# A change to a kernel

A Trainium2 kernel in raw Bass for eight cores. Each change is traced through the code before it is run; then its result is given, and at the end why.

## The inputs

From the reference program:

~~~python
kernel_name = 'mk_seq_preln_d1_jaxref_1024_43f8e2'
~~~

The reference program's inputs, by name, type and shape, before any split over the cores:

~~~text
L0_attn_x: float32 [8, 2048, 1024]
L0_attn_Wq: float32 [8, 16, 1024, 64]
L0_attn_bq: float32 [8, 16, 64]
L0_attn_Wk: float32 [8, 16, 1024, 64]
L0_attn_bk: float32 [8, 16, 64]
L0_attn_Wv: float32 [8, 16, 1024, 64]
L0_attn_bv: float32 [8, 16, 64]
L0_attn_Wo: float32 [8, 1024, 1024]
L0_attn_bo: float32 [8, 1024]
L0_attn_ln1_s: float32 [8, 1024]
L0_attn_ln1_b: float32 [8, 1024]
L0_attn_W1: float32 [8, 1024, 4096]
L0_attn_b1: float32 [8, 4096]
L0_attn_W2: float32 [8, 4096, 1024]
L0_attn_b2: float32 [8, 1024]
L0_attn_ln2_s: float32 [8, 1024]
L0_attn_ln2_b: float32 [8, 1024]
L0_ffn_norm_g: float32 [1024]
L0_ffn_norm_b: float32 [1024]
L0_ffn_slot_g: float32 [1024]
L0_ffn_slot_b: float32 [1024]
L0_ffn_scale: float32 [1]
L0_ffn_slot_embeds: float32 [16, 64, 1024]
L0_ffn_Wg: float32 [16, 1024, 2048]
L0_ffn_bg: float32 [16, 2048]
L0_ffn_Wu: float32 [16, 1024, 2048]
L0_ffn_bu: float32 [16, 2048]
L0_ffn_Wd: float32 [16, 2048, 1024]
L0_ffn_bd: float32 [16, 1024]
~~~

## The kernel

This version passes the check below. Parts that the changes do not touch are left out, as marked.

~~~python
import numpy as np
import concourse.bass as bass
import concourse.mybir as mybir
from concourse.bass_utils import run_bass_kernel_spmd
from contextlib import ExitStack
F32 = mybir.dt.float32
BF16 = mybir.dt.bfloat16
AF = mybir.ActivationFunctionType
ALU = mybir.AluOpType
AX = mybir.AxisListType
P, D, S = 128, 1024, 2048
DC, FC, NSUB = 8, 32, 8
NT, T = 4, 512
NEXP, SLOT, ES = 16, 64, 1024
# ... lines 15 to 17 left out
NSLOT = 12
EBLK = 384
ESLOT = 8
BCOLS = 104
B_BQ, B_BK, B_BV, B_BO, B_B1, B_B2 = 0, 8, 16, 24, 32, 64
B_L1S, B_L1B, B_L2S, B_L2B = 72, 80, 88, 96
C_SK, C_SKV, C_SUMK, C_SUMKV, C_KV = 0, 32, 64, 72, 80
# ... lines 25 to 35 stand in the diff
DOWN = ([(c, t) for c in range(DC) for t in (0, 1)],
        [(c, t) for c in range(6) for t in (2, 3)] + [(6, 2), (7, 2), (6, 3), (7, 3)],
        [(c, t) for t in (2, 3) for c in range(DC)])
def layer_units(i):
    for c, t in KVQ:
        for kind in "kvq":
            yield kind, i, c, t
    for t in range(NT):
# ... lines 44 to 56 left out
_in = {}
for _u, _x in enumerate(UNITS):
# ... lines 59 to 66 left out
for _x in UNITS:
    _kind = "o" if _x[0] == "d" else _x[0]
# ... lines 69 to 72 left out
        for j, kind in ((1, "k"), (2, "v"), (0, "q")):
# ... lines 74 to 88 left out
LAST = 2 * NSUB
# ... lines 90 to 95 left out
def tile_no(n, t):
    if n >= LAST:
        return 4 * LAST + 2 + END_TILES.index((n, t))
    return 4 * n + t + (4 if n < 0 else 2)
# ... lines 100 to 129 left out
for _n in range(1, LAST + 1):
    _kind, _i = ("o", (_n - 1) // 2) if _n % 2 else ("d", _n // 2 - 1)
    for _t in range(NT):
# ... lines 133 to 141 left out
        if _n < LAST or _t < 2:
            _prev = max(_prev + 8, later(AT[(_kind, _i, 7, _t)] + summed(_n), 24))
# ... lines 144 to 146 left out
        _list.sort(key=lambda x: pair_no(*x))
S0 = next(u for u in ROWS if ROWS[u] == (LAST, 0))
# ... lines 149 to 221 stand in the diff
    wblk = nc.dram_tensor("wblk", [NSUB * NBLK, P, 1024], F32, kind="ExternalInput").ap()
    bblob = nc.dram_tensor("bblob", [P, NSUB * BCOLS], F32, kind="ExternalInput").ap()
    ident = nc.dram_tensor("ident", [P, P], F32, kind="ExternalInput").ap()
# ... lines 225 to 234 stand in the diff
        CONSTS = st.enter_context(nc.sbuf_tensor("consts", [P, 112], F32))
        IDENTB = st.enter_context(nc.sbuf_tensor("identb", [P, P], BF16))
        IDENTF = st.enter_context(nc.sbuf_tensor("identf", [P, P], F32))
        FCONST = st.enter_context(nc.sbuf_tensor("fconst", [P, 48], F32))
        XB = st.enter_context(nc.sbuf_tensor("xb", [P, DC * S], BF16))
        H = st.enter_context(nc.sbuf_tensor("h", [P, DC * S], F32))
        RING = st.enter_context(nc.sbuf_tensor("ring", [P, NSLOT * 1024], BF16))
        YB = st.enter_context(nc.sbuf_tensor("yb", [P, 4 * T], F32))
        SQ = st.enter_context(nc.sbuf_tensor("sq", [P, 4 * T], BF16))
        XP = st.enter_context(nc.sbuf_tensor("xp", [P, 2 * T], BF16))
        R = st.enter_context(nc.sbuf_tensor("rstd", [P, T], F32))
        MR = st.enter_context(nc.sbuf_tensor("mrstd", [P, T], F32))
        BIAS = st.enter_context(nc.sbuf_tensor("bias", [P, NSUB * BCOLS], F32))
        ONES = st.enter_context(nc.sbuf_tensor("ones", [P, P], BF16))
# ... lines 249 to 254 stand in the diff
            return CONSTS[:, c:c + 1]
        ST3 = STREAM.ap().rearrange("p (c s) -> p c s", c=DC)
        def mm(te, out, w, x, start, stop):
            return te.matmul(out, w, x, start=start, stop=stop, skip_group_check=True)
        ld_se, ld_b, ld_id, ld_fc, st_se = sem("ld_se"), sem("ld_b"), sem("ld_id"), sem("ld_fc"), sem("st_se")
        ld_x = [sem(f"ld_x{t}") for t in range(NT)]
# ... lines 261 to 268 stand in the diff
        a_g, v_r, a_sqp, v_xp, a_h = sem("a_g"), sem("v_r"), sem("a_sqp"), sem("v_xp"), sem("a_h")
        a_row, v_row, v_app, a_xb, v_aff = sem("a_row"), sem("v_row"), sem("v_app"), sem("a_xb"), sem("v_aff")
        a_x0, v_x0, a_xn = sem("a_x0"), sem("v_x0"), sem("a_xn")
        p_m, p_blk = sem("p_m"), sem("p_blk")
        v_x, a_x, v_mx, a_e, v_es, v_t, a_t = (sem("v_x"), sem("a_x"), sem("v_mx"), sem("a_e"), sem("v_es"),
                                               sem("v_t"), sem("a_t"))
        v_s, a_s, v_mb, a_f, v_fs, v_c = sem("v_s"), sem("a_s"), sem("v_mb"), sem("a_f"), sem("v_fs"), sem("v_c")
        a_gl, v_gu, v_gt, a_eo, v_y = sem("a_gl"), sem("v_gu"), sem("v_gt"), sem("a_eo"), sem("v_y")
# ... lines 277 to 296 left out
        def xb(c, t):
            return XB[:, c * S + t * T: c * S + (t + 1) * T]
        def sums(t, j):
            return XBF3[:, 4 * j:4 * j + 4, t * 256:(t + 1) * 256].rearrange("p (c h) s -> p c h s", h=2)
        def quarters(x):
            return x.rearrange("p c (h s) -> p c h s", h=2)
# ... lines 303 to 316 stand in the diff
            return bank.ap().bitcast(BF16)[:, 0:1024]
# ... lines 318 to 326 stand in the diff
                if x[1] < 12:
                    return a_x, x[1] + 1
                return (a_x, 13 + (x[1] - 12) // 2) if x[1] % 2 else (v_x, (x[1] - 12) // 2 + 1)
            if kind == "a":
                return a_e, 4 * x[1] + x[2] + 1
# ... lines 332 to 338 stand in the diff
                return v_c, x[1] + 1
            if kind in "gu":
                return (a_gl if kind == "g" else v_gu), 4 * x[1] + x[2] + 1
# ... lines 342 to 354 stand in the diff
            return two(SQ, pair_no(n, t, p) % 2)
        def xp_sum(n, t, p):
# ... lines 357 to 359 left out
            return XP[:, (k % 2) * T:(k % 2 + 1) * T].unsqueeze(1)
# ... lines 361 to 365 left out
        def msq_bank(t):
            return PB[4 + 2 * (t % 2)]
        def mean_bank(t):
            return PB[5 + 2 * (t % 2)]
        XI3 = ximg.rearrange("p (c s) -> p c s", c=DC)
# ... lines 371 to 406 stand in the diff
            for b in range(len(BLOCKS)):
                if b >= NSLOT:
                    gp.wait_ge(p_u, DONE[b - NSLOT] + 1)
# ... lines 410 to 415 stand in the diff
                te.wait_ge(v_xp, 4 * r + 4)
                te.wait_ge(v_row, 2 * BANK_TILE[r] + 2)
                mm(te, msq_bank(t)[:, 0:T], ONES[:], XP[:, T:2 * T], True, True)
                mm(te, mean_bank(t)[:, 0:T], ONES[:], XP[:, 0:T], True, True).then_inc(p_stat, 4)
# ... lines 420 to 422 left out
            if p == 0 and tile_no(n, t) >= 2:
                te.wait_ge(v_row, 2 * BANK_TILE[tile_no(n, t)] + 2)
# ... lines 425 to 431 left out
        def pe_layers(te):
# ... lines 433 to 442 left out
            for u in range(NU):
# ... lines 444 to 483 left out
                else:
                    for q in range(4):
                        alone = i == NSUB - 1 and t >= 2
                        w = block((kind, i, t if alone else t - t % 2, c, q), alone or t % 2 == 0)
                        for j in range(8):
# ... lines 489 to 493 left out
                            last = mm(te, bank, w[:, j * P:(j + 1) * P], h1(fc, t), fc == 0, fc == FC - 1)
# ... lines 495 to 505 left out
        def pe_experts(te):
            te.wait_ge(v_id, 1)
            def free(x):
                for b in BEFORE[x]:
                    kind = b[0]
                    if kind == "n":
                        te.wait_ge(v_row, 2 * tile_no(LAST + 1, b[1]) + 2)
# ... lines 513 to 516 left out
            for x in PARTS:
                kind = x[0]
                if x == ("x", 8):
# ... lines 520 to 528 stand in the diff
                    k = x[1]
                    te.wait_ge(a_xn, 8 * (k // 4) + 8)
                    for dc in range(DC):
                        last = te.transpose(half_bf(bank, dc), XB[:, dc * S + k * P: dc * S + (k + 1) * P], IDENTB[:])
                elif kind == "a":
                    _, eb, t = x
                    if eb == 0 and t == 0:
                        te.wait_ge(ld_s2, 16)
                    for dc in range(DC):
                        last = mm(te, bank[:, 0:T], HBF[:, HB_SE + dc * ES + eb * P: HB_SE + dc * ES + (eb + 1) * P],
                                  xb(dc, t), dc == 0, dc == DC - 1)
                elif kind == "t":
                    _, eb, h = x
                    te.wait_ge(v_es, 3 * eb + 3)
                    for k in range(8):
# ... lines 544 to 558 stand in the diff
                        last = mm(te, bank[:, 0:T], XB[:, dc * S + k * P: dc * S + (k + 1) * P],
                                  HBF[:, HB_SE + dc * ES + h * T: HB_SE + dc * ES + (h + 1) * T], dc == 0, dc == DC - 1)
                elif kind == "c":
                    k = x[1]
                    te.wait_ge(v_fs, 3 * k + 3)
                    for p in range(8):
                        last = te.transpose(half_bf(bank, p), e_tokens(k)[:, p * P:(p + 1) * P], IDENTB[:])
# ... lines 566 to 574 stand in the diff
                            te.wait_ge(ld_e[b % ESLOT], 16 * (b // ESLOT + 1))
                        for k in range(4):
                            for e in range(2):
                                o = RB_SL + (4 * hf + k) * ES + (2 * p + e) * SLOT
                                last = mm(te, bank[e * SLOT:(e + 1) * SLOT, 0:T], RING[:, o:o + SLOT],
# ... lines 580 to 622 stand in the diff
                ac.wait_ge(v_x0, 8 * t + 2 * p + 2)
            elif n > 0:
                ac.wait_ge(v_r, residual_no(n, t, p) + 1)
            if summed(n):
# ... lines 627 to 629 left out
                if p == 1:
                    ac.wait_ge(p_stat, 4 * tile_no(n, 0))
                if add_no(n, t, p) >= 2:
                    ac.wait_ge(v_ss, add_no(n, t, p) - 1)
# ... lines 634 to 646 left out
        def act_rstd(ac, n, t):
            r = tile_no(n, t)
            ac.wait_ge(v_row, 2 * r + 1)
            if n == LAST + 1:
                ac.activation(R[:], R[:], AF.Ln, bias=ccol(C_EPS2), scale=1.0 + EPS_TOP).then_inc(a_row, 1)
            else:
                ac.activation(R[:], R[:], AF.Ln, bias=ccol(C_EPST if n <= 0 else C_EPSS)).then_inc(a_row, 1)
            ac.wait_ge(a_row, 3 * r + 2)
            ac.activation(R[:], R[:], AF.Exp, scale=-0.5).then_inc(a_row, 1)
        def act_xb(ac, n, t, c):
            ac.wait_ge(v_app, 4 * tile_no(n, t) + 2 * (c // 4) + 2)
            src = tile_of(n, t, c, c + 1)
            if n < 0:
                o = 16384 + c * ES + t * T
                if c == 0 and t == 0:
                    ac.wait_ge(v_sg, 2)
# ... lines 663 to 668 stand in the diff
                ac.activation(XB3[:, c:c + 1, t * T:(t + 1) * T], src, AF.Identity, bias=bcol(i, b + c),
                              scale=bcol(i, s + c)).then_inc(a_xb, 1)
        def act_x0(ac, t, c):
# ... lines 672 to 674 left out
            ac.activation(x, x, AF.Identity, bias=bcol(NSUB - 1, B_L2B + c)).then_inc(a_x0, 1)
        def act_xn(ac, t, c):
            if c == 0:
                ac.wait_ge(v_x0, (16, 16, 24, 32)[t])
            ac.wait_ge(v_app, 4 * tile_no(LAST + 1, t) + 2 * (c // 4) + 2)
            tmp = TMP3 if t == 2 else YB4
            ac.activation(halves(XB3[:, c:c + 1, t * T:(t + 1) * T]), tmp[:, c % 4:c % 4 + 1], AF.Identity,
                          bias=FCONST[:, FC_NB + c:FC_NB + c + 1],
# ... lines 683 to 787 left out
        def act_experts(ac):
# ... lines 789 to 803 left out
            act_rstd(ac, LAST + 1, 3)
            for k in range(8, 12):
# ... lines 806 to 813 stand in the diff
                    eb = x[1]
                    ac.wait_ge(v_mx, 5 * eb + 5)
                    if eb >= 2:
                        ac.wait_ge(p_m, PART[("t", eb - 2, 1)] + 1)
                    for t in range(NT):
                        ac.activation(e_slots(eb)[:, t * T:(t + 1) * T], PB[BANK[("a", eb, t)]][:, 0:T], AF.Exp,
                                      bias=ccol(C_NM + eb % 2),
# ... lines 821 to 854 stand in the diff
                ve.wait_ge(v_x0, 8 * t + 2 * p + 2)
            if (n, t) == (LAST + 1, 2):
                ve.wait_ge(v_x0, 24)
            elif k >= 2:
                ve.wait_ge(p_stat, k - 1)
            ve.tensor_tensor(xp_sum(n, t, p), tile_of(n, t, 2 * p, 2 * p + 1),
                             tile_of(n, t, 2 * p + 1, 2 * p + 2), ALU.add).then_inc(v_xp, 1)
        def dve_sum(ve, n, t, p):
            if p == 1:
                ve.tensor_tensor(sums(t, 0), quarters(xpair(t, 0)), quarters(xpair(t, 1)), ALU.add).then_inc(v_xs, 1)
            elif p > 1:
                ve.wait_ge(v_xs, xs_no(n, t, p - 1) + 1)
                ve.tensor_tensor(sums(t, 0), sums(t, 0), quarters(xpair(t, p)), ALU.add).then_inc(v_xs, 1)
# ... lines 868 to 939 left out
        def dve_att(ve, i, c, hf):
# ... lines 941 to 944 left out
            ve.scalar_tensor_tensor(HBF[:, c * S + hf * 1024: c * S + hf * 1024 + 1024],
                                    hcols(H_QF[c % 3] + 1024 * hf, 1024), ccol(C_KV + c),
                                    hcols(H_Z + 1024 * hf, 1024), ALU.mult, ALU.mult).then_inc(v_att, 1)
        def dve_layers(ve):
            ve.memset(ccol(C_EPST), EPS_TOP)
            ve.memset(ccol(C_EPSS), EPS_SUB)
            ve.memset(ccol(C_EPS2), EPS_TOP * EPS_TOP)
            ve.memset(ONES[:], 1.0 / D).then_inc(v_one, 1)
            ve.wait_ge(ld_fc, 16)
            ve.tensor_scalar(CONSTS[:, C_SG:C_SG + 8], FCONST[:, FC_SG:FC_SG + 8], FCONST[:, FC_SCALE:FC_SCALE + 1],
                             None, ALU.mult).then_inc(v_sg, 1)
            ve.tensor_scalar(CONSTS[:, C_SB:C_SB + 8], FCONST[:, FC_SB:FC_SB + 8], FCONST[:, FC_SCALE:FC_SCALE + 1],
# ... lines 957 to 962 stand in the diff
            for k, (n, t) in enumerate(FIRST):
                if k + 1 < len(FIRST):
# ... lines 965 to 975 left out
            for u in range(NU):
# ... lines 977 to 979 left out
                if kind == "k":
                    ve.wait_ge(a_k, NTH[x] + 1)
                    ve.scalar_tensor_tensor(hcols(H_E1), hcols(H_E1), 1.0, hcols(H_R1), ALU.min, ALU.add,
                                            accum_out=ccol(C_SK + 4 * c + t)).then_inc(v_kf, 1)
                elif kind == "v":
                    ve.wait_ge(p_u, u + 1)
                    ve.wait_ge(v_kf, NTH[x] + 1)
                    ve.scalar_tensor_tensor(hcols(H_R1), hcols(H_E1), 1.0, bank, ALU.mult, ALU.mult,
                                            accum_out=ccol(C_SKV + 4 * c + t)).then_inc(v_v, 1)
# ... lines 989 to 1059 left out
        def dve_experts(ve):
# ... lines 1061 to 1072 left out
            def scale_slots(eb):
                ve.wait_ge(a_e, 4 * eb + 4)
                ve.reduce_sum(ccol(C_S1 + eb % 2), CONSTS[:, C_SM + 4 * (eb % 2):C_SM + 4 * (eb % 2) + 4],
                              axis=AX.X).then_inc(v_es, 1)
                ve.wait_ge(v_es, 3 * eb + 1)
                ve.reciprocal(ccol(C_RS + eb % 2), ccol(C_S1 + eb % 2)).then_inc(v_es, 1)
                ve.wait_ge(v_es, 3 * eb + 2)
# ... lines 1080 to 1098 stand in the diff
                    ve.tensor_copy(HBF[:, o:o + D], eight(bank)).then_inc(v_x, 1)
                elif kind == "a":
                    _, eb, t = x
                    ve.wait_ge(p_m, m + 1)
# ... lines 1103 to 1141 stand in the diff
                    ve.wait_ge(a_gl, n + 1)
                    if n >= 4:
                        ve.wait_ge(p_m, PART[("r", x[1] - 1, x[2] // 2)] + 1)
                    ve.tensor_tensor(SQ[:, x[2] * T:(x[2] + 1) * T], (MR if n % 2 else R)[:], bank[:, 0:T],
                                     ALU.mult).then_inc(v_gu, 1)
                elif kind == "r":
                    _, p, h = x
                    ve.wait_ge(p_m, m + 1)
                    ve.tensor_copy(YBB[:, h * 1024:(h + 1) * 1024], eight(bank)).then_inc(v_gt, 1)
                elif kind == "y":
                    _, n, c, t = x
# ... lines 1153 to 1159 stand in the diff
            pe_experts(te)
        def scalar(ac):
# ... lines 1162 to 1184 left out
def prep_blobs(inp):
    f32 = np.float32
    blobs = {}
# ... lines 1188 to 1197 left out
    for i in range(NSUB):
# ... lines 1199 to 1206 left out
        img[:, B_L1B:B_L1B + 8] = _colimg(np.asarray(inp["L0_attn_ln1_b"][i], f32))
        img[:, B_L2S:B_L2S + 8] = _colimg(np.asarray(inp["L0_attn_ln2_s"][i], f32))
        img[:, B_L2B:B_L2B + 8] = _colimg(np.asarray(inp["L0_attn_ln2_b"][i], f32))
        bs.append(img)
    blobs["bblob"] = np.concatenate(bs, axis=1)
    blobs["ident"] = np.eye(P, dtype=f32)
    se = np.asarray(inp["L0_ffn_slot_embeds"], f32).reshape(ES, D)
# ... lines 1214 to 1225 stand in the diff
    fcb[:, FC_NG:FC_NG + 8] = _colimg(np.asarray(inp["L0_ffn_norm_g"], f32))
    fcb[:, FC_NB:FC_NB + 8] = _colimg(np.asarray(inp["L0_ffn_norm_b"], f32))
# ... lines 1228 to 1241 stand in the diff
    blobs = prep_blobs(inputs)
    nc = build_nc()
    in_maps = []
    for c in range(8):
        m = dict(blobs)
        m["ximg"] = _img_fm(np.ascontiguousarray(x[c]))
        in_maps.append(m)
# ... lines 1249 to 1254 left out
~~~

## The check

Each version is built for the chip and then run in the instruction-level simulator with its race detector on. The run must end, and the outputs must be finite and agree with the reference within bounds. A version can fail by a data race, a semaphore race, a deadlock, NaN or inf, wrong values, a read of memory that it has not written, or a refusal by the build. The simulator fills memory that was never written with NaN and refuses most reads of bytes that still belong to an earlier tile.

## Change 1, to the kernel above

~~~diff
--- before.py
+++ after.py
@@ -25,11 +25,12 @@
 C_EPST, C_EPSS, C_EPS2 = 88, 89, 90
 C_SG, C_SB = 91, 99
 C_MX, C_NM, C_SM, C_S1, C_RS = 0, 8, 16, 24, 26
-C_MXB, C_NMB, C_SMB, C_S1B, C_RSB = 32, 36, 40, 44, 46
-FC_NG, FC_NB, FC_SG, FC_SB, FC_SCALE = 0, 8, 16, 24, 32
+C_MXB, C_NMB, C_SMB, C_S1B, C_RSB = 32, 40, 44, 52, 56
+FC_NG, FC_NB, FC_SG, FC_SB, FC_SCALE, FC_M1, FC_M2 = 0, 8, 16, 24, 32, 40, 41
 H_Z, H_E0, H_R0, H_E1, H_R1 = 12288, 14336, 14848, 15360, 15872
 H_QF = (8192, 10240, 6144)
-HB_DT, HB_EO, HB_SE, HB_XT, HB_EW = 0, 0, 8192, 16384, 16384
+HB_EO, HB_DT, HB_SE, HB_XT, HB_EW = 0, 4096, 8192, 16384, 16384
+EMOVE = 192
 RB_SL, RB_E = 0, 8192
 KVQ = [(0, 0), (0, 1), (1, 0), (1, 1), (2, 0), (2, 1), (0, 2), (1, 2), (2, 2), (0, 3), (1, 3), (2, 3)]
 KVQ += [(c, t) for c in range(3, DC) for t in range(NT)]
@@ -149,73 +150,88 @@
 S2 = AT[("d", NSUB - 1, 0, 2)]
 S3 = AT[("d", NSUB - 1, 0, 3)]
 GROUPS = ((0, 1, 2, 3), (4, 5, 6), (7,))
+YS = [("y", n, c, t) for n in range(2) for t in range(NT) for c in range(DC)]
+YS += [("y", 2, 4 * q + c, t) for q in range(2) for t in range(NT) for c in range(4)]
+YAT = {6: (0, 5, 5, 4, 5, 5, 4, 4), 7: (4, 6, 6, 6, 5, 5, 8, 8)}
+def beside(p):
+    at = [[] for _ in range(8)]
+    if p < 4:
+        e1, e2 = 2 * p + 1, 2 * p + 2
+        if p > 0:
+            at[0] += [("t", 2 * p, 0), ("t", 2 * p, 1)]
+            at[1] += [("s", 2 * p, 0), ("s", 2 * p, 1)]
+        at[1] += [("a", e1, 0)]
+        at[2] += [("a", e1, t) for t in (1, 2, 3)]
+        at[3] += [("t", e1, 0), ("t", e1, 1), ("r", p, 1), ("s", e1, 0), ("s", e1, 1)]
+        for j in range(4):
+            at[4 + j] += [("a", e2, j)] if p < 3 else [("b", j, 0), ("b", j, 1)]
+        return at
+    if p == 4:
+        order = (("c0", "c1", "b4"), ("c2", "c3", "b5"), ("c4", "b6"), ("c5", "c6"), ("b7",), ("b8",), ("b9",), ("b10",))
+    elif p == 5:
+        order = (("c7", "c8", "b11"), ("c9", "c10", "b12"), ("c11", "b13"), ("c12", "c13"), ("b14",), ("b15",), (), ())
+    else:
+        order = (("c14", "c15"),) if p == 6 else ()
+    for j, names in enumerate(order):
+        for name in names:
+            k = int(name[1:])
+            at[j] += [("c", k)] if name[0] == "c" else [("b", k, 0), ("b", k, 1)]
+    if p >= 6:
+        for j in range(8):
+            k = 32 * (p - 6) + sum(YAT[p][:j])
+            at[j] += YS[k:k + YAT[p][j]]
+    at[3].append(("r", p, 1))
+    return at
 def expert_units():
     for k in range(12):
         yield "x", k
     for t in range(3):
         yield "a", 0, t
-    for k in range(12, 16):
+    for k in (12, 13):
         yield "x", k
-    for eb in range(8):
-        for t in range(3 if eb == 0 else 0, NT):
-            yield "a", eb, t
-        if eb > 0:
-            yield "t", eb - 1, 0
-            yield "t", eb - 1, 1
-        if eb == 4:
-            for dc in range(DC):
-                yield "s", 0, dc
-    for h in range(2):
-        yield "b", 0, h
-    for h in range(2):
-        yield "t", 7, h
-    for dc in range(DC):
-        yield "s", 1, dc
-    ys = [("y", n, c, t) for n in range(2) for t in range(NT) for c in range(DC)]
-    done = 0
+    yield "a", 0, 3
+    for k in (14, 15):
+        yield "x", k
+    for kind in "ts":
+        for h in range(2):
+            yield kind, 0, h
     for p in range(NEXP // 2):
-        for j in range(4):
-            yield "g", p, j
-            yield "u", p, j
-            if j == 2:
-                yield "r", p, 0
-            if p < 4:
-                k = 4 * p + j + 1
-                if k < 16:
-                    yield "b", k, 0
-                    yield "b", k, 1
-                yield "c", k - 1
-            for _ in range({4: 4, 5: 4, 7: 8}.get(p, 0)):
-                yield ys[done]
-                done += 1
-        yield "r", p, 1
-        yield "w", p
-    for t in range(NT):
-        for c in range(DC):
-            yield "y", 2, c, t
+        at = beside(p)
+        for j in range(8):
+            if j < 4:
+                yield "g", p, j
+                yield "u", p, j
+                if j == 2:
+                    yield "r", p, 0
+            else:
+                yield "w", p, (j - 4) // 2, j % 2
+            yield from at[j]
+    yield from YS[80:]
 PARTS = list(expert_units())
-PART = {x: k for k, x in enumerate(PARTS)}
+PART = {x: k for k, x in enumerate(x for x in PARTS if x[0] != "w" or x[3] == 1)}
 BANK = {}
 BEFORE = {}
 _in = {0: UNITS[NU - 4], 1: UNITS[NU - 3], 2: UNITS[NU - 2], 3: UNITS[NU - 1],
        4: ("n", 2), 5: ("n", 2), 6: ("n", 3), 7: ("n", 3)}
 _in.update({UBANK[_u]: UNITS[_u] for _u in range(NU - 4, NU)})
-_turn = {"main": 0, "six": 0}
+_turn = 0
 for _x in PARTS:
-    if _x[0] == "x" and _x[1] >= 12:
-        BANK[_x] = (3, 4, 5, 3)[_x[1] - 12]
-    elif _x[0] in "as":
-        BANK[_x] = _turn["six"] % 6
-        _turn["six"] += 1
-    elif _x[0] in "xbguy":
-        BANK[_x] = _turn["main"] % 4
-        _turn["main"] += 1
+    _kind = _x[0]
+    if _kind == "x":
+        BANK[_x] = _x[1] % 4 if _x[1] < 12 else 4 + _x[1] % 2
+    elif _kind == "a":
+        BANK[_x] = _x[2]
+    elif _kind == "b":
+        BANK[_x] = 2 * (_x[1] % 2) + _x[2]
+    elif _kind == "y":
+        BANK[_x] = _turn % 4
+        _turn += 1
     else:
-        BANK[_x] = {"t": 6 + _x[-1], "c": 4, "r": 5, "w": 6}[_x[0]]
-    BEFORE[_x] = [_in[BANK[_x]]] + ([_in[7]] if _x[0] == "w" else [])
+        BANK[_x] = {"g": 4, "u": 5, "t": 6 + _x[-1], "s": 6 + _x[-1], "r": 6 + _x[-1], "c": 6 + _x[1] % 2,
+                    "w": 6 + _x[2] if _kind == "w" else 0}[_kind]
+    BEFORE[_x] = [] if _kind == "w" and _x[3] == 1 else [_in[BANK[_x]]]
     _in[BANK[_x]] = _x
-    if _x[0] == "w":
-        _in[7] = _x
+YNO = {_x: k for k, _x in enumerate(x for x in PARTS if x[0] == "y")}
 def build_nc():
     nc = bass.Bass("TRN2", target_bir_lowering=False)
     ximg = nc.dram_tensor("ximg", [P, DC * S], F32, kind="ExternalInput").ap()
@@ -225,10 +241,12 @@
     seimg = nc.dram_tensor("seimg", [P, DC * ES], F32, kind="ExternalInput").ap()
     ewblk = nc.dram_tensor("ewblk", [EBLK, P, 2048], F32, kind="ExternalInput").ap()
     fcb = nc.dram_tensor("fcb", [P, 48], F32, kind="ExternalInput").ap()
-    bgimg = nc.dram_tensor("bgimg", [P, 1024], F32, kind="ExternalInput").ap()
-    bdimg = nc.dram_tensor("bdimg", [P, 512], F32, kind="ExternalInput").ap()
+    bgimg = nc.dram_tensor("bgimg", [P, 2560], F32, kind="ExternalInput").ap()
+    selimg = nc.dram_tensor("selimg", [P, 1024], F32, kind="ExternalInput").ap()
     ewb = nc.dram_tensor("ewb", [EBLK, P, 2048], BF16).ap()
     seb = nc.dram_tensor("seb", [P, DC * ES], BF16).ap()
+    bgb = nc.dram_tensor("bgb", [P, 2560], BF16).ap()
+    xsp = nc.dram_tensor("xsp", [P, DC * 1024], F32).ap()
     y = nc.dram_tensor("y", [P, DC * S], F32, kind="ExternalOutput").ap()
     with ExitStack() as st:
         STREAM = st.enter_context(nc.sbuf_tensor("stream", [P, DC * S], F32))
@@ -249,6 +267,7 @@
         PB = [st.enter_context(nc.psum_tensor(f"pb{j}", [P, T], F32)) for j in range(8)]
         HBF = H.ap().bitcast(BF16)
         XBF = XB.ap().bitcast(F32)
+        SBF = STREAM.ap().bitcast(BF16)
         def sem(name):
             return st.enter_context(nc.semaphore(name))
         def ccol(c):
@@ -261,8 +280,9 @@
         ld_w = [sem(f"ld_w{j}") for j in range(NSLOT)]
         ld_r = [sem(f"ld_r{t}") for t in range(NT)]
         ld_c, ld_s2, ld_bg, ld_bd, st_y = sem("ld_c"), sem("ld_s2"), sem("ld_bg"), sem("ld_bd"), sem("st_y")
+        st_bg, ld_sel, st_x, ld_rx = sem("st_bg"), sem("ld_sel"), sem("st_x"), sem("ld_rx")
         ld_e = [sem(f"ld_e{j}") for j in range(ESLOT)]
-        v_id, v_sel, v_xs, v_ss = sem("v_id"), sem("v_sel"), sem("v_xs"), sem("v_ss")
+        v_id, v_tab, v_xs, v_ss = sem("v_id"), sem("v_tab"), sem("v_xs"), sem("v_ss")
         v_one, v_sg, p_u, p_stat = sem("v_one"), sem("v_sg"), sem("p_u"), sem("p_stat")
         a_k, a_q, v_kf, v_v, v_qf = sem("a_k"), sem("a_q"), sem("v_kf"), sem("v_v"), sem("v_qf")
         v_sum, a_z, v_att = sem("v_sum"), sem("a_z"), sem("v_att")
@@ -303,14 +323,17 @@
         def ring(b):
             return RING[:, (b % NSLOT) * 1024:(b % NSLOT + 1) * 1024]
         def ew(b):
+            if b < EMOVE:
+                return SBF[:, (b % ESLOT) * 4096:(b % ESLOT) * 4096 + 2048]
             return HBF[:, HB_EW + (b % ESLOT) * 2048:HB_EW + (b % ESLOT + 1) * 2048]
         def two(buf, j):
             return buf[:, j * 2 * T:(j + 1) * 2 * T].rearrange("p (c s) -> p c s", c=2)
         FIRST = [(-1, 0), (-1, 1)] + [(0, t) for t in range(NT)]
-        BGT = RING[:, 10240:12288].bitcast(F32)
-        BDT = XP.ap().bitcast(F32)
-        SEL = YB[:, 1024:2048]
         YBB = YB.ap().bitcast(BF16)
+        BGT = YBB[:, 2048:4096]
+        BDT = BIAS.ap().bitcast(BF16)[:, 0:T]
+        SEL = XP
+        TAB, RAW, REST = XB[:, 0:2560], XBF[:, 2048:4608], XBF[:, 4608:7168]
         def half_bf(bank, k):
             return bank.ap().bitcast(BF16)[:, k * P:(k + 1) * P]
         def eight(bank):
@@ -318,9 +341,9 @@
         def e_slots(eb):
             return RING[:, RB_E + (eb % 2) * 2048:RB_E + (eb % 2 + 1) * 2048]
         def e_tokens(k):
-            return RING[:, RB_E + (k % 2) * 1024:RB_E + (k % 2 + 1) * 1024]
+            return RING[:, RB_E + (k % 4) * 1024:RB_E + (k % 4 + 1) * 1024]
         def pair_rows(q, p):
-            return SEL[32 * q:32 * q + 16, p * P:(p + 1) * P]
+            return SEL[64 * q:64 * q + 48, p * P:(p + 1) * P]
         def emptied_part(x):
             kind = x[0]
             if kind == "x":
@@ -332,7 +355,7 @@
             if kind == "t":
                 return (a_t if x[2] else v_t), x[1] + 1
             if kind == "s":
-                return (a_s if x[2] % 2 else v_s), 4 * x[1] + x[2] // 2 + 1
+                return (a_s if x[2] else v_s), x[1] + 1
             if kind == "b":
                 return a_f, 2 * x[1] + x[2] + 1
             if kind == "c":
@@ -342,13 +365,16 @@
             if kind == "r":
                 return v_gt, 2 * x[1] + x[2] + 1
             if kind == "w":
-                return a_eo, 2 * x[1] + 2
-            return v_y, 32 * x[1] + 8 * x[3] + x[2] + 1
+                return a_eo, 2 * x[1] + x[2] + 1
+            return v_y, YNO[x] + 1
         def dispatch(eb, h):
-            d3 = HBF[:, HB_DT:HB_DT + 16 * T].rearrange("p (k e) -> p k e", k=16)
-            return d3[:, 8 * h:8 * h + 8, (eb % 4) * P:(eb % 4 + 1) * P]
-        def slots(eh, dc):
-            return RING[:, RB_SL + dc * ES + eh * T:RB_SL + dc * ES + (eh + 1) * T]
+            o = HB_DT + (eb % 2) * 2048 + h * 1024
+            return HBF[:, o:o + 1024]
+        def slots(eb, h):
+            s3 = RING[:, RB_SL:RB_SL + DC * ES].rearrange("p (c s) -> p c s", c=DC)
+            return s3[:, 4 * h:4 * h + 4, eb * P:(eb + 1) * P]
+        def four(bank):
+            return bank[:, 0:T].rearrange("p (c s) -> p c s", c=4)
         def sq_pair(n, t, p):
             if (n, t) == (LAST + 1, 2):
                 return XB3[:, 2 * p:2 * p + 2, 3 * T:4 * T]
@@ -371,36 +397,52 @@
         def sync(sy):
             sy.dma_start(out=FCONST[:], in_=fcb).then_inc(ld_fc, 16)
             sy.dma_start(out=IDENTF[:], in_=ident).then_inc(ld_id, 16)
+            sy.dma_start(out=RAW, in_=bgimg).then_inc(ld_bg, 16)
             sy.dma_start(out=H[:, 0:DC * ES], in_=seimg).then_inc(ld_se, 16)
             for t in range(NT):
                 sy.dma_start(out=ST3[:, :, t * T:(t + 1) * T], in_=XI3[:, :, t * T:(t + 1) * T]).then_inc(ld_x[t], 16)
             sy.dma_start(out=BIAS[:], in_=bblob).then_inc(ld_b, 16)
+            sy.wait_ge(v_tab, 4)
+            sy.dma_start(out=bgb, in_=TAB).then_inc(st_bg, 16)
             sy.wait_ge(a_xb, 16)
             sy.dma_start(out=seb, in_=HBF[:, 16384:16384 + DC * ES]).then_inc(st_se, 16)
             sy.wait_ge(p_u, AT[("f", NSUB - 1, FC - 1, 1)] + 1)
             sy.dma_start(out=x0_tile(0), in_=XI3[:, :, 0:T]).then_inc(ld_r[0], 16)
             sy.wait_ge(v_x0, 8)
             sy.dma_start(out=x0_tile(1), in_=XI3[:, :, T:2 * T]).then_inc(ld_r[1], 16)
+            sy.wait_ge(v_x0, 16)
+            sy.dma_start(out=xsp.rearrange("p (c s) -> p c s", c=DC), in_=ST3[:, :, 0:2 * T]).then_inc(st_x, 16)
             sy.wait_ge(p_u, AT[("f", NSUB - 1, FC - 1, 3)] + 1)
             sy.dma_start(out=x0_tile(2), in_=XI3[:, :, 2 * T:3 * T]).then_inc(ld_r[2], 16)
             sy.wait_ge(p_u, NU)
             sy.dma_start(out=x0_tile(3), in_=XI3[:, :, 3 * T:4 * T]).then_inc(ld_r[3], 16)
             sy.wait_ge(st_se, 16)
             sy.dma_start(out=HBF[:, HB_SE:HB_SE + DC * ES], in_=seb).then_inc(ld_s2, 16)
-            sy.wait_ge(p_m, PART[("t", 7, 1)] + 1)
-            sy.dma_start(out=BGT, in_=bgimg).then_inc(ld_bg, 16)
-            sy.dma_start(out=BDT, in_=bdimg).then_inc(ld_bd, 16)
+            sy.wait_ge(st_x, 16)
+            sy.wait_ge(v_app, 4 * tile_no(LAST + 1, 1) + 4)
             sy.wait_ge(ld_c, 16 * EBLK)
-            sy.wait_ge(p_m, PART[("s", 1, DC - 1)] + 1)
             for b in range(EBLK):
-                if b >= ESLOT:
+                if b == ESLOT:
+                    sy.wait_ge(st_bg, 16)
+                    sy.wait_ge(a_xn, 32)
+                    sy.dma_start(out=BGT, in_=bgb[:, 0:2048]).then_inc(ld_bd, 16)
+                    sy.dma_start(out=BDT, in_=bgb[:, 2048:2560]).then_inc(ld_bd, 16)
+                if b == EMOVE:
+                    sy.wait_ge(p_m, PART[("s", 7, 1)] + 1)
+                if b == EMOVE + ESLOT:
+                    sy.wait_ge(p_blk, EMOVE)
+                    sy.dma_start(out=ST3[:, :, 0:2 * T],
+                                 in_=xsp.rearrange("p (c s) -> p c s", c=DC)).then_inc(ld_rx, 16)
+                if b >= ESLOT and not EMOVE <= b < EMOVE + ESLOT:
                     sy.wait_ge(p_blk, b - ESLOT + 1)
                 sy.dma_start(out=ew(b), in_=ewb[b]).then_inc(ld_e[b % ESLOT], 16)
-            for t in range(NT):
-                sy.wait_ge(v_y, 64 + 8 * (t + 1))
-                sy.dma_start(out=y.rearrange("p (c s) -> p c s", c=DC)[:, :, t * T:(t + 1) * T],
-                             in_=ST3[:, :, t * T:(t + 1) * T]).then_inc(st_y, 16)
-            sy.wait_ge(st_y, 16 * NT)
+            Y3 = y.rearrange("p (c s) -> p c s", c=DC)
+            for q in range(2):
+                for t in range(NT):
+                    sy.wait_ge(v_y, 64 + 16 * q + 4 * (t + 1))
+                    sy.dma_start(out=Y3[:, 4 * q:4 * q + 4, t * T:(t + 1) * T],
+                                 in_=ST3[:, 4 * q:4 * q + 4, t * T:(t + 1) * T]).then_inc(st_y, 16)
+            sy.wait_ge(st_y, 16 * 2 * NT)
         def casts(b):
             return min(EBLK, b * EBLK // BLOCK[("f", NSUB - 1, 0, 0)])
         def gpsimd(gp):
@@ -410,6 +452,8 @@
                 gp.dma_start(out=ring(b), in_=wblk[DRAM[b]]).then_inc(ld_w[b % NSLOT], 16)
                 for e in range(casts(b), casts(b + 1)):
                     gp.dma_start(out=ewb[e], in_=ewblk[e]).then_inc(ld_c, 16)
+            gp.wait_ge(a_xn, 32)
+            gp.dma_start(out=SEL[:], in_=selimg).then_inc(ld_sel, 16)
         def pe_stats(te, n, t, p):
             if summed(n):
                 r = tile_no(n, t)
@@ -520,9 +564,8 @@
                     for p in range(4):
                         pe_stats(te, LAST + 1, 3, p)
                 if x == ("g", 0, 0):
-                    te.wait_ge(ld_bg, 16)
-                    te.wait_ge(ld_bd, 16)
-                    te.wait_ge(v_sel, 4)
+                    te.wait_ge(ld_bd, 32)
+                    te.wait_ge(ld_sel, 16)
                 free(x)
                 bank = PB[BANK[x]]
                 if kind == "x":
@@ -544,15 +587,17 @@
                         last = te.transpose(half_bf(bank, k), e_slots(eb)[:, (8 * h + k) * P:(8 * h + k + 1) * P],
                                             IDENTB[:])
                 elif kind == "s":
-                    _, eh, dc = x
-                    if dc == 0:
+                    _, eb, h = x
+                    if h == 0:
                         te.wait_ge(v_x, 2)
                         te.wait_ge(a_x, 14)
-                        te.wait_ge(v_t, 4 * eh + 4)
-                        te.wait_ge(a_t, 4 * eh + 4)
-                    for k in range(16):
-                        last = mm(te, bank[:, 0:T], HBF[:, HB_XT + k * D + dc * P: HB_XT + k * D + (dc + 1) * P],
-                                  HBF[:, HB_DT + k * T: HB_DT + (k + 1) * T], k == 0, k == 15)
+                        te.wait_ge(v_t, eb + 1)
+                        te.wait_ge(a_t, eb + 1)
+                    for d in range(4):
+                        for k in range(16):
+                            o = HB_XT + k * D + (4 * h + d) * P
+                            last = mm(te, bank[:, d * P:(d + 1) * P], HBF[:, o:o + P],
+                                      dispatch(eb, k // 8)[:, (k % 8) * P:(k % 8 + 1) * P], k == 0, k == 15)
                 elif kind == "b":
                     _, k, h = x
                     for dc in range(DC):
@@ -566,9 +611,9 @@
                 elif kind in "gu":
                     _, p, j = x
                     b0 = p * 48 + j * 8 + (4 if kind == "u" else 0)
-                    if p == 0 and j == 0 and kind == "g":
-                        te.wait_ge(v_s, 8)
-                        te.wait_ge(a_s, 8)
+                    if j == 0 and kind == "g":
+                        te.wait_ge(v_s, p + 1)
+                        te.wait_ge(a_s, p + 1)
                     for hf in range(2):
                         for e in range(2):
                             b = b0 + 2 * hf + e
@@ -580,43 +625,40 @@
                                           ew(b0 + 2 * hf + e)[:, k * T:(k + 1) * T], hf == 0 and k == 0, False)
                                 if k == 3:
                                     last.then_inc(p_blk, 1)
-                    last = mm(te, bank[:, 0:T], pair_rows(j, p),
-                              BGT[32 * j:32 * j + 16, (T if kind == "u" else 0):(T if kind == "u" else 0) + T], False, True)
+                    o = 1024 * (j // 2) + (T if kind == "u" else 0)
+                    last = mm(te, bank[:, 0:T], pair_rows(j % 2, p),
+                              BGT[64 * (j % 2):64 * (j % 2) + 48, o:o + T], False, True)
                 elif kind == "r":
                     _, p, h = x
                     te.wait_ge(v_gu, 4 * p + 2 * h + 2)
                     for k in range(8):
                         last = te.transpose(half_bf(bank, k), SQ[:, (8 * h + k) * P:(8 * h + k + 1) * P], IDENTB[:])
                 elif kind == "w":
-                    p = x[1]
-                    for q in range(4):
-                        te.wait_ge(v_gt, 2 * p + q // 2 + 1)
-                        for hf in range(2):
-                            b0 = p * 48 + 32 + q * 4 + 2 * hf
+                    _, p, dh, hf = x
+                    te.wait_ge(v_gt, 2 * p + hf + 1)
+                    for q in (2 * hf, 2 * hf + 1):
+                        b0 = p * 48 + 32 + 8 * dh + 2 * q
+                        for e in range(2):
+                            te.wait_ge(ld_e[(b0 + e) % ESLOT], 16 * ((b0 + e) // ESLOT + 1))
+                        for k in range(4):
                             for e in range(2):
-                                te.wait_ge(ld_e[(b0 + e) % ESLOT], 16 * ((b0 + e) // ESLOT + 1))
-                            for k in range(2):
-                                fc = 4 * q + 2 * hf + k
-                                for dh in range(2):
-                                    for e in range(2):
-                                        o = fc * P + e * SLOT
-                                        last = mm(te, PB[6 + dh][e * SLOT:(e + 1) * SLOT, 0:T], YBB[:, o:o + SLOT],
-                                                  ew(b0 + e)[:, k * D + dh * T: k * D + (dh + 1) * T],
-                                                  q == 0 and hf == 0 and k == 0, False)
-                                        if k == 1 and dh == 1:
-                                            last.then_inc(p_blk, 1)
-                    for dh in range(2):
-                        last = mm(te, PB[6 + dh][:, 0:T], pair_rows(dh, p), BDT[32 * dh:32 * dh + 16, :], False, True)
+                                o = (4 * q + k) * P + e * SLOT
+                                last = mm(te, bank[e * SLOT:(e + 1) * SLOT, 0:T], YBB[:, o:o + SLOT],
+                                          ew(b0 + e)[:, k * T:(k + 1) * T], q == 0 and k == 0, False)
+                                if k == 3:
+                                    last.then_inc(p_blk, 1)
+                    if hf == 1:
+                        last = mm(te, bank[:, 0:T], pair_rows(dh, p), BDT[64 * dh:64 * dh + 48, :], False, True)
                 else:
                     _, n, c, t = x
-                    if c == 0 and t == 0:
-                        te.wait_ge(a_eo, 2 * GROUPS[n][-1] + 2)
-                        if n == 0:
-                            te.wait_ge(v_c, 16)
+                    te.wait_ge(a_eo, 2 * GROUPS[n][-1] + (2 if n < 2 or c >= 4 else 1))
+                    if n == 0:
+                        te.wait_ge(v_c, 4 * t + 4)
                     for p in GROUPS[n]:
                         last = mm(te, bank[:, 0:T], HBF[:, HB_EO + p * D + c * P: HB_EO + p * D + (c + 1) * P],
                                   XB[:, p * S + t * T: p * S + (t + 1) * T], p == GROUPS[n][0], p == GROUPS[n][-1])
-                last.then_inc(p_m, 1)
+                if x in PART:
+                    last.then_inc(p_m, 1)
         def act_squares(ac, n, t, p):
             k = pair_no(n, t, p)
             if n == LAST + 1:
@@ -663,6 +705,8 @@
                 ac.activation(HBF[:, o:o + T].unsqueeze(1), src, AF.Identity, bias=ccol(C_SB + c),
                               scale=ccol(C_SG + c)).then_inc(a_xb, 1)
             elif n == 0:
+                if c == 0 and t == 0:
+                    ac.wait_ge(st_bg, 16)
                 ac.activation(XB3[:, c:c + 1, t * T:(t + 1) * T], src, AF.Identity).then_inc(a_xb, 1)
             else:
                 i, s, b = (n - 1) // 2, B_L1S if n % 2 else B_L2S, B_L1B if n % 2 else B_L2B
@@ -806,8 +850,8 @@
                 rows_of(k)
             for c in range(DC):
                 act_xn(ac, 3, c)
-            for m, x in enumerate(PARTS):
-                kind, bank = x[0], PB[BANK[x]]
+            for x in PARTS:
+                m, kind, bank = PART.get(x), x[0], PB[BANK[x]]
                 if kind == "x" and x[1] in (13, 15):
                     rows_of(x[1])
                 elif kind == "a" and x[2] == 3:
@@ -821,34 +865,29 @@
                                       accum_out=ccol(C_SM + 4 * (eb % 2) + t)).then_inc(a_e, 1)
                 elif kind == "t" and x[2] == 1:
                     ac.wait_ge(p_m, m + 1)
-                    ac.activation(dispatch(x[1], 1), eight(bank).rearrange("p (k e) -> p k e", k=8),
-                                  AF.Identity).then_inc(a_t, 1)
-                elif kind == "s" and x[2] % 2:
+                    ac.activation(dispatch(x[1], 1), eight(bank), AF.Identity).then_inc(a_t, 1)
+                elif kind == "s" and x[2] == 1:
                     ac.wait_ge(p_m, m + 1)
-                    ac.activation(slots(x[1], x[2]), bank[:, 0:T], AF.Identity).then_inc(a_s, 1)
+                    ac.activation(slots(x[1], 1), four(bank), AF.Identity).then_inc(a_s, 1)
                 elif kind == "b" and x[2] == 1:
                     k = x[1]
                     ac.wait_ge(v_mb, 3 * k + 3)
-                    if k >= 2:
-                        ac.wait_ge(p_m, PART[("c", k - 2)] + 1)
-                    elif k < 2:
-                        ac.wait_ge(p_m, PART[("t", 6, 1)] + 1)
+                    ac.wait_ge(p_m, PART[("c", k - 4) if k >= 4 else ("t", 7, 1)] + 1)
                     for h in range(2):
                         ac.activation(e_tokens(k)[:, h * T:(h + 1) * T], PB[BANK[("b", k, h)]][:, 0:T], AF.Exp,
-                                      bias=ccol(C_NMB + k % 2),
-                                      accum_out=ccol(C_SMB + 2 * (k % 2) + h)).then_inc(a_f, 1)
+                                      bias=ccol(C_NMB + k % 4),
+                                      accum_out=ccol(C_SMB + 2 * (k % 4) + h)).then_inc(a_f, 1)
                 elif kind == "g":
                     n = 4 * x[1] + x[2]
                     ac.wait_ge(p_m, m + 1)
                     if n >= 2:
                         ac.wait_ge(v_gu, n - 1)
                     ac.activation((MR if n % 2 else R)[:], bank[:, 0:T], AF.Gelu).then_inc(a_gl, 1)
-                elif kind == "w":
-                    p = x[1]
+                elif kind == "w" and x[3] == 1:
+                    _, p, dh, _ = x
                     ac.wait_ge(p_m, m + 1)
-                    for dh in range(2):
-                        o = HB_EO + p * D + dh * T
-                        ac.activation(HBF[:, o:o + T], PB[6 + dh][:, 0:T], AF.Identity).then_inc(a_eo, 1)
+                    o = HB_EO + p * D + dh * T
+                    ac.activation(HBF[:, o:o + T], bank[:, 0:T], AF.Identity).then_inc(a_eo, 1)
         def dve_xp(ve, n, t, p):
             k = pair_no(n, t, p)
             if n == LAST + 1:
@@ -957,6 +996,14 @@
                              None, ALU.mult).then_inc(v_sg, 1)
             ve.wait_ge(ld_id, 16)
             ve.tensor_copy(IDENTB[:], IDENTF[:]).then_inc(v_id, 1)
+            ve.wait_ge(ld_bg, 16)
+            ve.tensor_copy(TAB, RAW).then_inc(v_tab, 1)
+            ve.wait_ge(v_tab, 1)
+            ve.scalar_tensor_tensor(REST, TAB, FCONST[:, FC_M1:FC_M1 + 1], RAW, ALU.mult, ALU.add).then_inc(v_tab, 1)
+            ve.wait_ge(v_tab, 2)
+            ve.tensor_copy(TAB, REST).then_inc(v_tab, 1)
+            ve.wait_ge(v_tab, 3)
+            ve.scalar_tensor_tensor(TAB, TAB, FCONST[:, FC_M2:FC_M2 + 1], REST, ALU.mult, ALU.add).then_inc(v_tab, 1)
             ve.wait_ge(ld_se, 16)
             for p in range(4):
                 dve_xp(ve, -1, 0, p)
@@ -1080,19 +1127,14 @@
                 ve.tensor_scalar(e_slots(eb), e_slots(eb), ccol(C_RS + eb % 2), None, ALU.mult).then_inc(v_es, 1)
             def scale_tokens(k):
                 ve.wait_ge(a_f, 2 * k + 2)
-                ve.reduce_sum(ccol(C_S1B + k % 2), CONSTS[:, C_SMB + 2 * (k % 2):C_SMB + 2 * (k % 2) + 2],
+                ve.reduce_sum(ccol(C_S1B + k % 4), CONSTS[:, C_SMB + 2 * (k % 4):C_SMB + 2 * (k % 4) + 2],
                               axis=AX.X).then_inc(v_fs, 1)
                 ve.wait_ge(v_fs, 3 * k + 1)
-                ve.reciprocal(ccol(C_RSB + k % 2), ccol(C_S1B + k % 2)).then_inc(v_fs, 1)
+                ve.reciprocal(ccol(C_RSB + k % 4), ccol(C_S1B + k % 4)).then_inc(v_fs, 1)
                 ve.wait_ge(v_fs, 3 * k + 2)
-                ve.tensor_scalar(e_tokens(k), e_tokens(k), ccol(C_RSB + k % 2), None, ALU.mult).then_inc(v_fs, 1)
-            ve.wait_ge(a_xn, 32)
-            for q in range(4):
-                one = IDENTF[32 * q:32 * q + 16, 32 * q:32 * q + 16]
-                ve.tensor_copy(SEL[32 * q:32 * q + 16, :].rearrange("p (e s) -> p e s", e=16),
-                               one.unsqueeze(2).broadcast_to([16, 16, SLOT])).then_inc(v_sel, 1)
-            for m, x in enumerate(PARTS):
-                kind, bank = x[0], PB[BANK[x]]
+                ve.tensor_scalar(e_tokens(k), e_tokens(k), ccol(C_RSB + k % 4), None, ALU.mult).then_inc(v_fs, 1)
+            for x in PARTS:
+                m, kind, bank = PART.get(x), x[0], PB[BANK[x]]
                 if kind == "x" and x[1] in (12, 14):
                     ve.wait_ge(p_m, m + 1)
                     o = HB_XT + x[1] * D
@@ -1103,39 +1145,33 @@
                     if t == 0 and eb >= 2:
                         ve.wait_ge(v_mx, 5 * (eb - 1))
                     ve.reduce_max(ccol(C_MX + 4 * (eb % 2) + t), bank[:, 0:T], axis=AX.X).then_inc(v_mx, 1)
-                    if t == 1 and eb > 0:
-                        scale_slots(eb - 1)
                     if t == 3:
                         ve.wait_ge(v_mx, 5 * eb + 4)
                         ve.reduce_max(ccol(C_NM + eb % 2), CONSTS[:, C_MX + 4 * (eb % 2):C_MX + 4 * (eb % 2) + 4],
                                       axis=AX.X, negate=True).then_inc(v_mx, 1)
-                        if eb == 7:
-                            scale_slots(7)
                 elif kind == "t" and x[2] == 0:
+                    scale_slots(x[1])
                     ve.wait_ge(p_m, m + 1)
-                    ve.tensor_copy(dispatch(x[1], 0), eight(bank).rearrange("p (k e) -> p k e", k=8)).then_inc(v_t, 1)
-                elif kind == "s" and x[2] % 2 == 0:
+                    ve.tensor_copy(dispatch(x[1], 0), eight(bank)).then_inc(v_t, 1)
+                elif kind == "s" and x[2] == 0:
                     ve.wait_ge(p_m, m + 1)
-                    ve.tensor_copy(slots(x[1], x[2]), bank[:, 0:T]).then_inc(v_s, 1)
+                    ve.tensor_copy(slots(x[1], 0), four(bank)).then_inc(v_s, 1)
                 elif kind == "b":
                     _, k, h = x
                     ve.wait_ge(p_m, m + 1)
-                    if h == 0 and k >= 2:
-                        ve.wait_ge(v_mb, 3 * (k - 1))
-                    ve.reduce_max(ccol(C_MXB + 2 * (k % 2) + h), bank[:, 0:T], axis=AX.X).then_inc(v_mb, 1)
+                    if h == 0 and k >= 4:
+                        ve.wait_ge(v_mb, 3 * (k - 3))
+                    ve.reduce_max(ccol(C_MXB + 2 * (k % 4) + h), bank[:, 0:T], axis=AX.X).then_inc(v_mb, 1)
                     if h == 1:
                         ve.wait_ge(v_mb, 3 * k + 2)
-                        ve.reduce_max(ccol(C_NMB + k % 2), CONSTS[:, C_MXB + 2 * (k % 2):C_MXB + 2 * (k % 2) + 2],
+                        ve.reduce_max(ccol(C_NMB + k % 4), CONSTS[:, C_MXB + 2 * (k % 4):C_MXB + 2 * (k % 4) + 2],
                                       axis=AX.X, negate=True).then_inc(v_mb, 1)
-                        if k == 0:
-                            scale_tokens(0)
                 elif kind == "c":
                     k = x[1]
+                    scale_tokens(k)
                     ve.wait_ge(p_m, m + 1)
                     ve.tensor_copy(XB3[:, :, k * P:(k + 1) * P],
                                    eight(bank).rearrange("p (e s) -> p e s", e=8)).then_inc(v_c, 1)
-                    if k + 1 < 16:
-                        scale_tokens(k + 1)
                 elif kind == "u":
                     n = 4 * x[1] + x[2]
                     ve.wait_ge(p_m, m + 1)
@@ -1153,7 +1189,9 @@
                     ve.wait_ge(p_m, m + 1)
                     xo = ST3[:, c, t * T:(t + 1) * T]
                     if n > 0:
-                        ve.wait_ge(v_y, 32 * (n - 1) + 8 * t + c + 1)
+                        ve.wait_ge(v_y, YNO["y", n - 1, c, t] + 1)
+                    elif c == 0 and t == 0:
+                        ve.wait_ge(ld_rx, 16)
                     ve.tensor_tensor(xo, xo, bank[:, 0:T], ALU.add).then_inc(v_y, 1)
         def tensor(te):
             pe_layers(te)
@@ -1214,12 +1252,12 @@
     blobs["seimg"] = _img_fm(se)
     wg = np.asarray(inp["L0_ffn_Wg"], f32).reshape(NEXP // 2, 2, 2, 4, P, 4, T)
     wu = np.asarray(inp["L0_ffn_Wu"], f32).reshape(NEXP // 2, 2, 2, 4, P, 4, T)
-    wd = np.asarray(inp["L0_ffn_Wd"], f32).reshape(NEXP // 2, 2, 4, 2, 2, P, D)
+    wd = np.asarray(inp["L0_ffn_Wd"], f32).reshape(NEXP // 2, 2, 4, 4, P, 2, T)
     ew = np.empty((NEXP // 2, 48, P, 2048), f32)
     gu = ew[:, 0:32].reshape(NEXP // 2, 4, 2, 2, 2, P, 4, T)
     gu[:, :, 0] = wg.transpose(0, 5, 2, 1, 4, 3, 6)
     gu[:, :, 1] = wu.transpose(0, 5, 2, 1, 4, 3, 6)
-    ew[:, 32:48] = wd.transpose(0, 2, 3, 1, 5, 4, 6).reshape(NEXP // 2, 16, P, 2048)
+    ew[:, 32:48] = wd.transpose(0, 5, 2, 1, 4, 3, 6).reshape(NEXP // 2, 16, P, 2048)
     ew[:, 0:32] = gu.reshape(NEXP // 2, 32, P, 2048)
     blobs["ewblk"] = ew.reshape(EBLK, P, 2048)
     fcb = np.zeros((P, 48), f32)
@@ -1228,14 +1266,19 @@
     fcb[:, FC_SG:FC_SG + 8] = _colimg(np.asarray(inp["L0_ffn_slot_g"], f32))
     fcb[:, FC_SB:FC_SB + 8] = _colimg(np.asarray(inp["L0_ffn_slot_b"], f32))
     fcb[:, FC_SCALE] = np.asarray(inp["L0_ffn_scale"], f32).reshape(-1)[0]
+    term = np.arange(P) % 64 // 16
+    fcb[:, FC_M1] = -(term >= 1).astype(f32)
+    fcb[:, FC_M2] = -(term >= 2).astype(f32)
     blobs["fcb"] = fcb
-    bg = np.zeros((4, 32, 1024), f32)
-    bg[:, 0:NEXP, 0:T] = np.asarray(inp["L0_ffn_bg"], f32).reshape(NEXP, 4, T).transpose(1, 0, 2)
-    bg[:, 0:NEXP, T:2 * T] = np.asarray(inp["L0_ffn_bu"], f32).reshape(NEXP, 4, T).transpose(1, 0, 2)
-    blobs["bgimg"] = bg.reshape(P, 1024)
-    bd = np.zeros((4, 32, T), f32)
-    bd[0:2, 0:NEXP] = np.asarray(inp["L0_ffn_bd"], f32).reshape(NEXP, 2, T).transpose(1, 0, 2)
-    blobs["bdimg"] = bd.reshape(P, T)
+    part = np.zeros((2, 4, NEXP, 2560), f32)
+    bg = np.stack([np.asarray(inp[n], f32).reshape(NEXP, 2, 2, T) for n in ("L0_ffn_bg", "L0_ffn_bu")], axis=3)
+    part[:, 0:3, :, 0:2048] = bg.transpose(2, 0, 1, 3, 4).reshape(2, 1, NEXP, 2048)
+    bd = np.asarray(inp["L0_ffn_bd"], f32).reshape(NEXP, 2, T)
+    part[:, 0:3, :, 2048:2560] = bd.transpose(1, 0, 2).reshape(2, 1, NEXP, T)
+    blobs["bgimg"] = part.reshape(P, 2560)
+    sel = np.zeros((2, 4, NEXP, NEXP, SLOT), f32)
+    sel[:, 0:3] = np.eye(NEXP, dtype=f32)[:, :, None]
+    blobs["selimg"] = sel.reshape(P, ES)
     return blobs
 def kernel(**inputs):
     x = np.asarray(inputs["L0_attn_x"], np.float32)
~~~

### Trace

1. The diff, in order.
- Constants: `C_MXB..C_RSB` go to four turns; `FC_M1`, `FC_M2` are new; `HB_EO`=0, `HB_DT`=4096; `EMOVE`=192.
- Schedule: `beside`, `YS`, `YAT`; "w" split into (dh, hf); new `PART`, `BANK`, `YNO`.
- DRAM: `bgimg` widened; `selimg`, `bgb`, `xsp` added. Semaphores `st_bg`, `ld_sel`, `st_x`, `ld_rx`, `v_tab` added.
- Views: `ew` in STREAM below block 192, in H from there; `BGT` in YB, `BDT` in BIAS, `SEL` = XP, `TAB/RAW/REST` in XB; four `e_tokens`; new `dispatch`, `slots`.
- sync: spill of STREAM tiles 0 and 1, table round trip, new expert loop, restore, eight output stores. gpsimd: `SEL` load.
- PE, ACT, DVE: waits and shapes follow the new parts; host images repacked.

2. Consts. MXB 32..39, NMB 40..43, SMB 44..51, S1B 52..55, RSB 56..59: disjoint and below `C_SUMK`=64. Does DVE overwrite NMB of turn k-4 early? `c(k-4)` precedes `b(k)` in the list, and its `scale_tokens` waits `a_f` 2(k-4)+2, so ACT has read it.

3. Bias tables. Term 0: M1=M2=0, so REST=x and TAB=bf16(x). Term 1: REST=x-hi and TAB takes it. Term 2: REST=x-hi, TAB=mid, then TAB=REST-mid. Rows 48..63 of each half are zero and only 48 are used. Each DVE step waits for the one before through `v_tab`. TAB is bf16 columns 0..2559, RAW 4096..9215, REST 9216..14335: no overlap. Is XB reused too soon? `ac.wait_ge(st_bg, 16)` stands before the first `n == 0` write, and `st_bg` follows `v_tab` 4. Closed.

4. BGT, BDT, SEL. sync and gpsimd wait `a_xn` 32, behind `v_app` and the row statistics, so the last uses of YB, XP and the early BIAS columns lie before. `SEL` is cast fp32 to bf16 by a GpSimd DMA, the issuer the Trainium skill's DMA page requires for a cast. PE waits `ld_bd` 32, the full total of two DMAs, so mixing there is harmless.

5. PSUM. "s" runs four complete 16-matmul groups one after another in disjoint columns of one bank. A later start clears bits but not finished data, as the skill's PSUM page states. "w" opens bank 6 with dh 0, hf 0, then `at[4]`, then hf 1. Can a part in between take bank 6 or 7? `at[4..7]` holds only "a", "b" and "y", all in banks 0 to 3. "r", "t", "s" and "c" lie in `at[0..3]`. Closed.

6. Order of parts. p=0 gives a1 and a2, p=1 a3 and a4, p=2 a5 and a6, p=3 a7. `s(p)` precedes `g(p,0)`. Token parts: b4 waits c0, b10 waits c6, b15 waits c11; each c comes earlier in the list. YAT sums are 32 and 48, so `YS[80:]` holds the last 16. YS 64 starts at p=7, j=6, after w(7,0,1) at j=5, and its wait is `a_eo` 15, which that part raises. No cycle appears.

7. Dispatch and EO. `dispatch(eb)` reuses the slot of eb-2; DVE waits `p_m` of t(eb,0), later on PE than s(eb-2,1). EO of pairs 4..7 falls on 4096..8191 after s(7,1). Closed.

8. STREAM use. Slot j takes fp32 columns 2048j..2048j+1023, which is tiles 0 and 1 of chunk j, exactly what `xsp` saved. sync waits `st_x` and `v_app` before loading. The restore waits `p_blk` 192, and DVE waits `ld_rx` before the first y. Closed; the order inside `END_TILES` is left out.

9. Block counts. Each pair raises `p_blk` 48 times in block order: 32 in g/u, 16 in w. Block 191 is the last of p=3. `ld_e[b % ESLOT]` is still one semaphore per slot number, shared between the STREAM slot and the H slot.

10. The move at 192. For b=184..191 sync waits `p_blk` 177..184. For b=192 it waits only `p_m` of s(7,1), and `if b >= ESLOT and not EMOVE <= b < EMOVE + ESLOT` skips the `p_blk` wait for 192..199. s(7,1) stands in `at[3]` of p=3, when `p_blk` is only 176; the w blocks 176..191 come later. The destinations are disjoint: 184 is in STREAM, 192 in H, whose XT is dead by then. The bytes are therefore safe from overwriting.

11. Is the semaphore safe too? Blocks 184 and 192 both add 16 to `ld_e[0]`. PE waits 16*(184//8+1)=384 before block 184. sync reaches 192 after `p_blk` 184, which means blocks 0..183 were consumed; nothing says that block 184 has landed or that PE's wait on 384 has passed. With `ld_e[0]` at 368, increments of 192 may count toward 384. The same holds for 185 with 193, up to 191 with 199. Everywhere else a slot's next load waits for the consumption of the one before, which orders it after the wait.

12. Does queue order close it? The Trainium skill's DMA page says completion is not FIFO per issuing engine and that two DMAs in flight sharing one semaphore let a wait pass early; it asks for one semaphore per in-flight slot. No printed line supplies the missing order. The waits at 200 and after come too late for 192..199.

13. Weighing. Layout, banks, values and progress close. The open place is `ld_e` for blocks 184..199: two unordered DMAs on one semaphore with an intermediate wait. That is met at the end of pair 3 on any schedule, because no wait orders increment and wait. The forecast is a semaphore race; the doubt is whether the detector credits loads from one queue with order.

Verdict before the run: it fails with a semaphore race (chance of passing: 30 in 100).

### Result

The version failed with a semaphore race.

~~~text
SemaphoreRace: SP (I-455) increments semaphore 134:ld_e0 from 384 to 400 and is not ordered after PE (I-36135)'s wait for it >= 384, which can be met by SP (I-439) (incremented it to 384) and also by this update: on hardware the wait may pass after either.
~~~

## Why change 1 failed

Another version passed the same check. Against the failing version:

~~~diff
--- before.py
+++ after.py
@@ -281,7 +281,7 @@
         ld_r = [sem(f"ld_r{t}") for t in range(NT)]
         ld_c, ld_s2, ld_bg, ld_bd, st_y = sem("ld_c"), sem("ld_s2"), sem("ld_bg"), sem("ld_bd"), sem("st_y")
         st_bg, ld_sel, st_x, ld_rx = sem("st_bg"), sem("ld_sel"), sem("st_x"), sem("ld_rx")
-        ld_e = [sem(f"ld_e{j}") for j in range(ESLOT)]
+        ld_e = [sem(f"ld_e{j}") for j in range(2 * ESLOT)]
         v_id, v_tab, v_xs, v_ss = sem("v_id"), sem("v_tab"), sem("v_xs"), sem("v_ss")
         v_one, v_sg, p_u, p_stat = sem("v_one"), sem("v_sg"), sem("p_u"), sem("p_stat")
         a_k, a_q, v_kf, v_v, v_qf = sem("a_k"), sem("a_q"), sem("v_kf"), sem("v_v"), sem("v_qf")
@@ -326,6 +326,10 @@
             if b < EMOVE:
                 return SBF[:, (b % ESLOT) * 4096:(b % ESLOT) * 4096 + 2048]
             return HBF[:, HB_EW + (b % ESLOT) * 2048:HB_EW + (b % ESLOT + 1) * 2048]
+        def loaded(b):
+            if b < EMOVE:
+                return ld_e[b % ESLOT], 16 * (b // ESLOT + 1)
+            return ld_e[ESLOT + b % ESLOT], 16 * ((b - EMOVE) // ESLOT + 1)
         def two(buf, j):
             return buf[:, j * 2 * T:(j + 1) * 2 * T].rearrange("p (c s) -> p c s", c=2)
         FIRST = [(-1, 0), (-1, 1)] + [(0, t) for t in range(NT)]
@@ -435,7 +439,7 @@
                                  in_=xsp.rearrange("p (c s) -> p c s", c=DC)).then_inc(ld_rx, 16)
                 if b >= ESLOT and not EMOVE <= b < EMOVE + ESLOT:
                     sy.wait_ge(p_blk, b - ESLOT + 1)
-                sy.dma_start(out=ew(b), in_=ewb[b]).then_inc(ld_e[b % ESLOT], 16)
+                sy.dma_start(out=ew(b), in_=ewb[b]).then_inc(loaded(b)[0], 16)
             Y3 = y.rearrange("p (c s) -> p c s", c=DC)
             for q in range(2):
                 for t in range(NT):
@@ -617,7 +621,7 @@
                     for hf in range(2):
                         for e in range(2):
                             b = b0 + 2 * hf + e
-                            te.wait_ge(ld_e[b % ESLOT], 16 * (b // ESLOT + 1))
+                            te.wait_ge(*loaded(b))
                         for k in range(4):
                             for e in range(2):
                                 o = RB_SL + (4 * hf + k) * ES + (2 * p + e) * SLOT
@@ -639,7 +643,7 @@
                     for q in (2 * hf, 2 * hf + 1):
                         b0 = p * 48 + 32 + 8 * dh + 2 * q
                         for e in range(2):
-                            te.wait_ge(ld_e[(b0 + e) % ESLOT], 16 * ((b0 + e) // ESLOT + 1))
+                            te.wait_ge(*loaded(b0 + e))
                         for k in range(4):
                             for e in range(2):
                                 o = (4 * q + k) * P + e * SLOT
~~~

`ld_e[b % ESLOT]` counts loads into two places once `ew(b)` moves from STREAM to H at `EMOVE` = 192. Block 184 raises `ld_e[0]` to 16·(184//8+1) = 384, and block 192 raises it from 384 to 400. PE waits for 384 before block 184. The line `if b >= ESLOT and not EMOVE <= b < EMOVE + ESLOT` drops the `p_blk` wait for 192..199. What remains for block 192 is `p_m` of `("s", 7, 1)`, issued at `p_blk` 176, and `p_blk` >= 184 left from block 191. Both can hold before PE passes its wait on block 184. So block 192's update can meet that wait, as the message says.

The repair's `loaded(b)` gives blocks from 192 on eight semaphores of their own, used by the DMA increment and both PE waits. That cures the fault: no later load can raise the old count, and the new slots regain `p_blk` from 200 on.

A chip is exposed: by the Trainium skill's DMA page, engines finish independently, completion is not FIFO per issuing engine, and partial counts of two DMAs sharing a semaphore can pass a wait early. PE could then read stale bytes of block 184 (not run).

The trace in hindsight. The forecast was right. Steps 10 to 12 decided it: the skipped wait, the 384 and 16-more arithmetic, and the DMA page's rule.

Recounted: 16·(184//8+1) = 384, 3·48 + 32 = 176, `p_blk` 184 from block 191; all hold. Step 2's "`c(k-4)` precedes `b(k)` in the list" holds for every k from 4 to 15, from c0 before b4 to c11 before b15.

The result settles step 13's doubt: the detector does not order a later load's increment after an earlier load's because both come from one queue. Step 8 left `END_TILES` open, and the passing version keeps those lines.

To carry over. When a rotating DMA buffer moves and its reuse wait is dropped because the new bytes are free, check that the completion semaphore has moved too: if it has not, a new load's increment must be ordered after its last old wait or after the increments that wait counts.
